# A change to a kernel

A Trainium2 kernel in raw Bass. Each change is traced through the code before it is run; then its result is given, and at the end why.

## The inputs

From the reference program:

~~~python
kernel_name = 'mk_adaln_d2_jaxref_r8_ba14d4'
~~~

The reference program's inputs, by name, type and shape:

~~~text
L0_attn_x: float32 [32, 256, 128]
L0_attn_Wq: float32 [128, 128]
L0_attn_Wk: float32 [128, 128]
L0_attn_Wv: float32 [128, 128]
L0_attn_Wo: float32 [128, 128]
L0_attn_ln_g: float32 [128]
L0_attn_ln_b: float32 [128]
L0_attn_head_scales: float32 [8]
L0_attn_head_dirs: float32 [8, 3]
L0_ffn_gate_w: bfloat16 [32, 128]
L0_ffn_bias: float32 [32]
L0_ffn_W1: bfloat16 [32, 128, 64]
L0_ffn_W3: bfloat16 [32, 128, 64]
L0_ffn_W2: bfloat16 [32, 64, 128]
L0_ffn_sw1: bfloat16 [64, 128]
L0_ffn_sw3: bfloat16 [64, 128]
L0_ffn_sw2: bfloat16 [128, 64]
L0_c: float32 [32, 128]
L0_wmod: float32 [128, 768]
L1_attn_Wk: float32 [128, 128]
L1_attn_bk: float32 [128]
L1_attn_Wq: float32 [128, 128]
L1_attn_bq: float32 [128]
L1_attn_Wv: float32 [128, 128]
L1_attn_bv: float32 [128]
L1_attn_Wbeta: float32 [16, 128]
L1_attn_bbeta: float32 [16]
L1_attn_conv_k: float32 [128, 4]
L1_attn_conv_q: float32 [128, 4]
L1_attn_conv_v: float32 [128, 4]
L1_attn_rms_w: float32 [8]
L1_attn_Wout: float32 [128, 128]
L1_attn_bout: float32 [128]
L1_ffn_norm_scale: float32 [128]
L1_ffn_w_router: float32 [8, 128]
L1_ffn_w_up: float32 [8, 704, 128]
L1_ffn_w_down: float32 [8, 128, 352]
L1_c: float32 [32, 128]
L1_wmod: float32 [128, 768]
~~~

## The kernel

This version passes the check below. Parts that the changes do not touch are left out, as marked.

~~~python
from contextlib import ExitStack
import numpy as np
import concourse.bass as bass
from concourse import mybir
F32 = mybir.dt.float32
BF16 = mybir.dt.bfloat16
U32 = mybir.dt.uint32
ALU = mybir.AluOpType
ACT = mybir.ActivationFunctionType
AX = mybir.AxisListType
B, T, D = 32, 256, 128
N = B * T
LN_EPS = 1e-5
RMS_EPS = 1e-6
CH = 512
NCH = N // CH
BPC = CH // T
H0, DH0 = 8, 16
GROUPS, PER = 2, 4
SLOT = 32
# ... lines 21 to 29 left out
def constants():
# ... lines 31 to 33 left out
    f["ident"] = np.eye(128)
    f["center"] = np.eye(128) - 1.0 / 128
    f["mean"] = np.full((128, 128), 1.0 / 128)
# ... lines 37 to 57 left out
    f["before"] = p[:, None] < p[None, :]
# ... lines 59 to 83 left out
class Scope(ExitStack):
# ... lines 85 to 87 left out
    def sb(self, name, shape, dt=F32):
        return self.enter_context(self.nc.sbuf_tensor(f"{self.name}_{name}", shape, dt))
    def ps(self, name, shape=(128, 512), dt=F32):
        return self.enter_context(self.nc.psum_tensor(f"{self.name}_{name}", list(shape), dt))
    def sems(self, names, tag=""):
        made = {n: self.nc.alloc_semaphore(f"{self.name}_{n}{tag}") for n in names.split()}
        self.taken += made.values()
        return Named(made)
# ... lines 96 to 102 left out
def setup_phase(nc, dram, g):
    with Scope(nc, "setup") as s:
# ... lines 105 to 110 left out
        ps = s.ps("mod", (128, 2, 6, B))
        k = s.sems("tables_in tab_bf weights_in silu_done mod_done mod_read raw_gates abs_done sign_done sign_scaled")
# ... lines 113 to 127 left out
        def _(pe):
            pe.wait_ge(k.silu_done, 1)
            for layer in range(2):
                for j in range(6):
                    last = nc.tensor.matmul(ps[:, layer, j, :], wmod[:, layer, 128 * j:128 * j + 128],
# ... lines 133 to 135 left out
        def _(dve):
# ... lines 137 to 139 left out
            nc.vector.tensor_copy(g.mod[:, :, :, :], ps[:, :, :, :]).then_inc(k.mod_read, 1)
            dve.wait_ge(k.mod_read, 1)
            for layer in range(2):
                for half in range(2):
                    nc.vector.tensor_scalar(g.mod[:, layer, 3 * half + 1, :], g.mod[:, layer, 3 * half + 1, :],
                                            1.0, None, ALU.add)
                    gate = g.mod[:, layer, 3 * half + 2, :]
# ... lines 147 to 154 left out
            for layer in range(2):
                for half in range(2):
                    nc.vector.scalar_tensor_tensor(g.mod[:, layer, 3 * half + 2, :], absv[:, layer, half, :], 0.25,
                                                   sign[:, layer, half, :], ALU.max, ALU.mult)
RC = CH // SLOT
class Rstd:
    STEPS = 3
    MAGIC = float(0x5F3759DF)
    def __init__(self, s, name, count=RC, parts=True, room=None):
        if room is not None:
            self.turned, self.out = room[0].rearrange("p (n i) -> p n i", i=SLOT), room[1]
        elif parts:
            self.turned = s.sb(f"{name}_turned", [128, count, SLOT])
            self.out = s.sb(f"{name}_out", [128, count * SLOT])
        self.v = s.sb(f"{name}_v", [128, count])
        self.y = s.sb(f"{name}_y", [128, count])
        self.t = s.sb(f"{name}_t", [128, count])
        self.count = count
        s.sems(f"{name}_turn {name}_v {name}_guess {name}_newton {name}_out")
        self.turn_done, self.v_done, self.guess_done, self.newton_done, self.out_done = s.taken[-5:]
    def run(self, nc, dve, psum, eps, it):
        run_roots(nc, dve, [self], [psum], eps, it)
    def root(self, nc, dve, it):
        newton_roots(nc, dve, [self], it)
def run_roots(nc, dve, group, psums, eps, it, made=None):
    for n, (r, psum) in enumerate(zip(group, psums)):
        if made:
            dve.wait_ge(made[n], it + 1)
        nc.vector.transpose(r.turned[:, :, :].rearrange("p n i -> p (n i)"), psum).then_inc(r.turn_done, 1)
    for r in group:
        dve.wait_ge(r.turn_done, it + 1)
        nc.vector.tensor_scalar(r.v[:, :], r.turned[:, :, 0], eps, None, ALU.add).then_inc(r.v_done, 1)
    for r in group:
        dve.wait_ge(r.v_done, it + 1)
    newton_roots(nc, dve, group, it)
    for r in group:
        nc.vector.transpose(r.out[:, :].rearrange("p (n i) -> p n i", i=SLOT),
                            r.y[:, :, None].to_broadcast([128, r.count, SLOT])).then_inc(r.out_done, 1)
    for r in group:
        dve.wait_ge(r.out_done, it + 1)
def newton_roots(nc, dve, group, it):
    for r in group:
        nc.vector.tensor_scalar(r.y[:, :].bitcast(mybir.dt.int32), r.v[:, :].bitcast(mybir.dt.int32),
                                -0.5, Rstd.MAGIC, ALU.mult, ALU.add).then_inc(r.guess_done, 1)
    for n in range(Rstd.STEPS):
        before = 3 * Rstd.STEPS * it + 3 * n
        for r in group:
            if n == 0:
                dve.wait_ge(r.guess_done, it + 1)
            else:
                dve.wait_ge(r.newton_done, before)
            nc.vector.scalar_tensor_tensor(r.t[:, :], r.y[:, :], -0.5, r.y[:, :], ALU.mult, ALU.mult)\
                .then_inc(r.newton_done, 1)
        for r in group:
            dve.wait_ge(r.newton_done, before + 1)
            nc.vector.tensor_tensor(r.t[:, :], r.t[:, :], r.v[:, :], ALU.mult).then_inc(r.newton_done, 1)
        for r in group:
            dve.wait_ge(r.newton_done, before + 2)
            nc.vector.scalar_tensor_tensor(r.y[:, :], r.t[:, :], 1.5, r.y[:, :], ALU.add, ALU.mult)\
                .then_inc(r.newton_done, 1)
    for r in group:
# ... lines 216 to 362 stand in the diff
ROW_OFF = [SLOT * n * (n + 1) // 2 for n in range(KB + 1)]
EARLY_OFF = [SLOT * n * (n - 1) // 2 for n in range(KB + 1)]
def attention_phase(nc, dram, g):
    with Scope(nc, "attn") as s:
        w = s.sb("w", [128, 5, GROUPS, 128])
        wo = s.sb("wo", [128, GROUPS, 128])
        dirs = s.sb("dirs", [128, 2, GROUPS, 128])
        hs = s.sb("hs", [128, GROUPS])
        share = s.sb("share", [128, 2, GROUPS])
        tq = s.sb("tq", [128, 2, GROUPS, T])
        tk = s.sb("tk", [128, 2, GROUPS, T])
        q = s.sb("q", [128, 2, GROUPS, T])
        kk = s.sb("k", [128, 2, GROUPS, T])
        q_diag = s.sb("q_diag", [128, GROUPS, KB, PER, SLOT])
        v_rows = s.sb("v_rows", [128, GROUPS * KB, SLOT])
        v_diag = s.sb("v_diag", [128, GROUPS * KB, PER, SLOT])
        geo_rows = s.sb("geo_rows", [128, 2, T])
        less_qp = s.sb("less_qp", [128, T])
        run_max = s.sb("run_max", [128, T])
        run_min = s.sb("run_min", [128, T])
        geo_cols = s.sb("geo_cols", [128, 2, 2, KB, SLOT])
        kp_wide = s.sb("kp_wide", [128, 2, GROUPS, KB, SLOT])
        geo_own = s.sb("geo_own", [128, 2, GROUPS, KB, SLOT])
        mx = s.sb("mx", [128, GROUPS, KB])
        p_att = s.sb("p_att", [128, GROUPS, ROW_OFF[KB]])
        p_geo = s.sb("p_geo", [128, GROUPS, EARLY_OFF[KB]])
        p_own = s.sb("p_own", [128, GROUPS, KB, SLOT])
        PITCH = T + SLOT
        turned = s.sb("turned", [128, 2, GROUPS, KB * PITCH])
# ... lines 392 to 396 left out
        score = [s.ps(f"score{i}") for i in range(BANKS)]
        F = [s.ps(f"front{i}") for i in range(3)]
        O = [s.ps(f"out{i}") for i in range(2)]
        k = s.sems("w_in cleared ones share_ready q_made qr_made k_made kr_made v_made q_row k_row kp_made"
# ... lines 401 to 403 left out
        by_bank = [s.sems("scored max_read att_exp", n) for n in range(BANKS)]
        by_group = [s.sems("q_diag geo_exp att_turned geo_turned att_weighed geo_weighed", gr) for gr in range(GROUPS)]
        block = s.block()
        tokens = lambda b: bass.ds(b * T, T)
# ... lines 408 to 422 left out
        def _(pe):
# ... lines 424 to 426 left out
            def project(out, n, b, sem):
                for gr in range(GROUPS):
                    last = nc.tensor.matmul(out[:, gr * T:(gr + 1) * T], w[:, n, gr, :], g.xnT[:, tokens(b)],
# ... lines 430 to 493 left out
            def step(b, par, ahead):
# ... lines 495 to 497 left out
                if ahead:
                    front_qk(b + 1)
                scores(b, par, 1)
                if ahead:
# ... lines 502 to 504 left out
                if ahead:
# ... lines 506 to 508 left out
                if not ahead:
# ... lines 510 to 512 left out
        def _(act):
            act.wait_ge(k.cleared, 3)
            def geo_exps(b, par, gr):
# ... lines 516 to 518 left out
                for n in range(1, KB):
                    nc.scalar.activation(p_geo[:, gr, EARLY_OFF[n]:EARLY_OFF[n + 1]],
                                         kp_wide[:, par, gr, 0:n, :].rearrange("p n i -> p (n i)"), ACT.Exp,
                                         scale=geo_cols[:, par, 0, n, gr:gr + 1], bias=geo_cols[:, par, 1, n, gr:gr + 1])
                act.wait_ge(k.geo_own, 3 * (b + 1))
                nc.scalar.activation(p_own[:, gr], geo_own[:, par, gr], ACT.Exp).then_inc(by_group[gr].geo_exp, 1)
            def att_exps(b, gr):
                act.wait_ge(by_group[gr].att_turned, b)
                for bank in range(BANKS):
                    act.wait_ge(by_bank[bank].max_read, GROUPS * b + gr + 1)
                    for n, (at, c, size) in KEYS_AT.items():
                        if at == bank:
                            last = nc.scalar.activation(p_att[:, gr, ROW_OFF[n]:ROW_OFF[n + 1]],
                                                        score[at][:, c:c + SLOT * (n + 1)], ACT.Exp, bias=mx[:, gr, n:n + 1])
                    last.then_inc(by_bank[bank].att_exp, 1)
            def front(b, par):
# ... lines 535 to 537 left out
                nc.scalar.activation(geo_rows[:, :, :].rearrange("p s t -> p (s t)"), F[2][:, :], ACT.Copy)\
# ... lines 539 to 541 left out
                nc.scalar.activation(less_qp[:, :], F[2][:, 0:T], ACT.Copy, scale=-1.0).then_inc(k.less_qp, 1)
                act.wait_ge(k.kp_made, b + 1)
                nc.scalar.activation(kp_wide[:, par].rearrange("p g n i -> p (g n i)"), F[0][:, :], ACT.Copy)\
                    .then_inc(k.kp_copied, 1)
            def step(b, par, ahead):
# ... lines 547 to 550 left out
                if ahead:
                    ahead(b + 1, 1 - par)
            steps(act, front, step)
        @block.vector
        def _(dve):
# ... lines 556 to 649 left out
            def add(b):
                dve.wait_ge(k.out_made, b + 1)
                x = g.xT[:, tokens(b)]
                nc.vector.scalar_tensor_tensor(x, F[2][:, 0:T], g.mod[:, 0, 2, bass.ds(b, 1)], x, ALU.mult, ALU.add)\
# ... lines 654 to 660 left out
            def step(b, par, ahead):
# ... lines 662 to 664 left out
                if ahead:
# ... lines 666 to 668 left out
                if ahead:
                    front_k(b + 1)
                turn_geo(b, 0)
                if ahead:
                    front_v(b + 1)
                turn_att(b, 1)
                if ahead:
                    front_extremes(b + 1)
                turn_geo(b, 1)
                if ahead:
                    front_cols(b + 1, 1 - par)
                outputs(b)
                if not ahead:
# ... lines 682 to 684 left out
        def _(pool):
            def diagonal(out, rows, mask, count, size):
                return nc.gpsimd.tensor_tensor(out, rows[:, :, None, :].to_broadcast([128, count, PER, size]),
# ... lines 688 to 730 left out
            def step(b, par, ahead):
                if ahead:
                    ahead(b + 1, 1 - par)
            pool.wait_ge(k.ones, PER)
            steps(pool, front, step)
class Chain:
    def __init__(self, eng, sem, per, it):
        self.eng, self.sem, self.per, self.it, self.n = eng, sem, per, it, 0
    def __call__(self, ins, wait=True):
# ... lines 740 to 742 left out
        if wait:
            self.done()
    def done(self):
        self.eng.wait_ge(self.sem, self.per * self.it + self.n)
TILES = CH // 128
ROW = D + E0
def route_phase(nc, dram, g):
    CHOICES = TILES * K0
    with Scope(nc, "route") as s:
        gate_w = s.sb("gate_w", [128, E0], BF16)
        gate_wf = s.sb("gate_wf", [128, E0])
        bias = s.sb("bias", [128, E0])
# ... lines 755 to 759 left out
        before = s.sb("before", [128, 128], BF16)
# ... lines 761 to 763 left out
        sq = s.sb("sq", [128, PAR, CH])
        unit = s.sb("unit", [128, PAR, CH])
        h2 = s.sb("h2", [128, PAR, CH])
        rows = s.sb("rows", [128, PAR, TILES, ROW])
# ... lines 768 to 787 left out
        rstd = [Rstd(s, f"rstd{par}") for par in range(PAR)]
        slots_ps, turned = s.ps("slots_ps"), s.ps("turned")
        bank = [[s.ps(f"bank{n}{par}") for n in range(3)] for par in range(PAR)]
        mid, up1, shared, var, up3, small = ([bank[par][n] for par in range(PAR)] for n in (0, 0, 0, 1, 1, 2))
        c = s.sems("w_in zeroed consts cleared zero_out rows_read counted slots_done held tail")
        k = [s.sems("rows_out centered squared var unit modulated logits up1 up3 turned score sig1 mask counted"
                    " route spread hid_part hid shared_made x_done slots_added", par) for par in range(PAR)]
        block = s.block()
        STEPS = 2 * TILES + 11 + CHOICES
        LAST = NCH // PAR - 1
        cols = lambda i, par: bass.ds(i * (PAR * CH) + par * CH, CH)
        both = range(PAR)
        @block.sync
        def _(sp):
            sp.dma_start(gate_w[:, :], dram["gate_w"]).then_inc(c.w_in, 16)
            sp.dma_start(bias[:, :], dram["gate_bias"].to_broadcast([128, E0])).then_inc(c.w_in, 16)
# ... lines 804 to 807 left out
            for i in range(5):
                sp.dma_start(acc[:, i * 13 * D:(i + 1) * 13 * D], zero[:, :]).then_inc(c.zero_out, 16)
            sp.dma_start(g.rows[N:N + CAP, :], zero[:, 0:ROW]).then_inc(c.zero_out, 16)
            for i in range(0, NCH // PAR):
                for par in both:
                    sp.wait_ge(c.rows_read, PAR * i + par + 1)
                    sp.wait_ge(k[par].route, STEPS * i + 2 * TILES + 9)
                    sp.dma_start(g.rows[cols(i, par), :].rearrange("(r p) c -> p r c", p=128), rows[:, par])\
                        .then_inc(k[par].rows_out, 16)
            for par in both:
                sp.wait_ge(k[par].rows_out, 16 * (NCH // PAR))
            sp.wait_ge(c.zero_out, 16 * 6)
        @block.tensor
        def _(pe):
            pe.wait_ge(c.consts, 5)
            nc.tensor.matmul(slots_ps[:, 0:3 * E0], zero_bf[:, :], zero_bf[:, 0:3 * E0], start=True, stop=False)
            def norm(i):
                for par in both:
                    pe.wait_ge(k[par].x_done, i)
                    nc.tensor.matmul(mid[par][:, :], g.t("center"), g.xT[:, cols(i, par)], start=True, stop=True)\
                        .then_inc(k[par].centered, 1)
                for par in both:
                    pe.wait_ge(k[par].squared, i + 1)
                    nc.tensor.matmul(var[par][:, :], g.t("mean"), sq[:, par, :], start=True, stop=True)\
                        .then_inc(k[par].var, 1)
            def up_and_turn(i):
                for par in both:
                    pe.wait_ge(k[par].modulated, i + 1)
# ... lines 836 to 851 left out
            def count(i):
                for par in both:
                    pe.wait_ge(k[par].route, STEPS * i + 2 * TILES + 4)
# ... lines 855 to 866 left out
            def add_slots(i):
                for par in both:
                    pe.wait_ge(k[par].route, STEPS * (i + 1))
# ... lines 870 to 888 left out
        def _(act):
            def modulate(i):
                for par in both:
                    act.wait_ge(k[par].centered, i + 1)
                    nc.scalar.activation(sq[:, par, :], mid[par][:, :], ACT.Square).then_inc(k[par].squared, 1)
                for par in both:
                    act.wait_ge(k[par].unit, i + 1)
                    act.wait_ge(k[par].turned, i)
                    for j in range(BPC):
                        b = i * (PAR * BPC) + par * BPC + j
                        last = nc.scalar.activation(h2[:, par, j * T:(j + 1) * T], unit[:, par, j * T:(j + 1) * T],
                                                    ACT.Identity, scale=g.mod[:, 0, 4, bass.ds(b, 1)],
                                                    bias=g.mod[:, 0, 3, bass.ds(b, 1)])
                    last.then_inc(k[par].modulated, 1)
# ... lines 903 to 923 left out
        def _(dve):
# ... lines 925 to 927 left out
            nc.vector.tensor_copy(before[:, :], g.t("before")).then_inc(c.consts, 1)
# ... lines 929 to 939 left out
            def norm(i):
                run_roots(nc, dve, rstd, [var[par][:, :] for par in both], LN_EPS, i, [k[par].var for par in both])
                for par in both:
                    nc.vector.tensor_tensor(unit[:, par, :], mid[par][:, :], rstd[par].out[:, :], ALU.mult)\
                        .then_inc(k[par].unit, 1)
            def choose(i):
                then = [Chain(dve, k[par].route, STEPS, i) for par in both]
                for par in both:
                    dve.wait_ge(k[par].score, i + 1)
                    then[par](nc.vector.tensor_tensor(biased[:, par], score[:, par], per_tile(bias), ALU.add), wait=False)
# ... lines 950 to 1053 left out
        def _(pool):
            wide = lambda ap: ap.to_broadcast([128, CHOICES, E0])
            for i in range(0, NCH // PAR):
                for par in both:
                    pool.wait_ge(k[par].slots_added, i)
                    pool.wait_ge(k[par].route, STEPS * i + 2 * TILES + 4)
# ... lines 1060 to 1068 left out
def experts_phase(nc, dram, g):
    with Scope(nc, "exp") as s:
# ... lines 1071 to 1074 left out
        rows = s.sb("rows", [128, E0 * ROW])
# ... lines 1076 to 1081 left out
        ps = [[s.ps(f"{n}{par}") for n in ("x", "up", "h", "down")] for par in range(PAR)]
        PART = 8
        w = s.sems("w_in padded w13 w2 added")
        gathered = [s.sems("gathered", q).gathered for q in range(E0 // PART)]
        k = [s.sems("staged turned x_copied up sig part hid h_turned h_copied down y", par) for par in range(PAR)]
# ... lines 1087 to 1092 left out
        def _(pool):
# ... lines 1094 to 1099 left out
            for e in range(E0):
# ... lines 1101 to 1105 left out
                nc.gpsimd.indirect_dma_start(g.acc, bass.IndirectOffsetOnAxis(g.slot_token[:, e:e + 1], 0),
                                             y[:, e * D:(e + 1) * D], None, compute_op=ALU.add).then_inc(w.added, 16)
            pool.wait_ge(w.added, 16 * E0)
        @block.tensor
        def _(pe):
            pe.wait_ge(w.w13, 1)
            pe.wait_ge(w.w2, 1)
            for i in range(0, E0 // PAR):
                for par in range(PAR):
                    pe.wait_ge(k[par].staged, i + 1)
                    nc.tensor.transpose(ps[par][0][:, 0:128], xg[:, par, :], g.t("ident")).then_inc(k[par].turned, 1)
                for par in range(PAR):
                    pe.wait_ge(k[par].x_copied, i + 1)
                    nc.tensor.matmul(ps[par][1][:, 0:2 * I0], xgT[:, par, :], w13[:, bass.ds(i * PAR + par, 1), :]
                                     .rearrange("p e i -> p (e i)"), start=True, stop=True).then_inc(k[par].up, 1)
                for par in range(PAR):
                    pe.wait_ge(k[par].hid, i + 1)
                    nc.tensor.transpose(ps[par][2][:, 0:128], hid[:, par, :], g.t("ident")).then_inc(k[par].h_turned, 1)
# ... lines 1124 to 1128 left out
        def _(act):
            act.wait_ge(w.w_in, 32)
            nc.scalar.activation(w2[:, :, :], w2_bf[:, :, :], ACT.Copy).then_inc(w.w2, 1)
            for i in range(0, E0 // PAR):
                for par in range(PAR):
                    act.wait_ge(k[par].turned, i + 1)
                    nc.scalar.activation(xgT[:, par, :], ps[par][0][:, 0:128], ACT.Copy).then_inc(k[par].x_copied, 1)
                for par in range(PAR):
                    act.wait_ge(k[par].up, i + 1)
                    nc.scalar.activation(sig[:, par, :], ps[par][1][:, 0:I0], ACT.Sigmoid).then_inc(k[par].sig, 1)
                for par in range(PAR):
                    act.wait_ge(k[par].h_turned, i + 1)
                    nc.scalar.activation(hidT[:, par, :], ps[par][2][0:I0, 0:128], ACT.Copy).then_inc(k[par].h_copied, 1)
# ... lines 1142 to 1167 left out
GT = 8
def project_phase(nc, dram, g):
    LEAD = CONV - 1
    HEADS_IN_BLOCK = SLOT // DH1
    ROOTS = 2 * RC * HEADS_IN_BLOCK
    with Scope(nc, "proj") as s:
# ... lines 1174 to 1176 left out
        bias = s.sb("bias", [128, 4])
        taps = s.sb("taps", [128, 3, CONV])
        last_bias = s.sb("last_bias", [128, 3])
        rows = s.sb("rows", [128, PAR, TILES, D])
        unit = s.sb("unit", [128, PAR, CH])
# ... lines 1182 to 1188 left out
        rstd = [Rstd(s, f"rstd{par}", room=(sq2[:, par, 0, :], sq2[:, par, 1, :])) for par in range(PAR)]
        root = [Rstd(s, f"root{par}", ROOTS, parts=False) for par in range(PAR)]
        bank = [[s.ps(f"bank{i}{par}") for i in range(4)] for par in range(PAR)]
        turned, var, mid, made, sums = ([bank[par][0] for par in range(PAR)], [bank[par][0] for par in range(PAR)],
                                        [bank[par][1] for par in range(PAR)], bank,
                                        [bank[par][0:2] for par in range(PAR)])
        c = s.sems("w_in wide zeroed")
        k = [s.sems("rows_in turned x_added x_out centered squared var unit modulated made0 made1 made2 made3"
# ... lines 1197 to 1201 left out
        LAST = NCH // PAR - 1
        cols = lambda i, par: bass.ds(i * (PAR * CH) + par * CH, CH)
        both = range(PAR)
# ... lines 1205 to 1219 left out
        def _(pe):
            pe.wait_ge(c.wide, 2)
            def turn(i):
                for par in both:
                    pe.wait_ge(k[par].rows_in, 16 * (i + 1))
                    pe.wait_ge(k[par].padded0, i)
                    for r in range(TILES):
                        last = nc.tensor.transpose(turned[par][:, 128 * r:128 * r + 128], rows[:, par, r, :], g.t("ident"))
                    last.then_inc(k[par].turned, 1)
            def center(i):
# ... lines 1230 to 1232 left out
                    nc.tensor.matmul(mid[par][:, :], g.t("center"), g.xT[:, cols(i, par)], start=True, stop=True)\
# ... lines 1234 to 1237 left out
                    nc.tensor.matmul(var[par][:, :], g.t("mean"), unit[:, par, :], start=True, stop=True)\
# ... lines 1239 to 1268 left out
        def _(act):
# ... lines 1270 to 1277 left out
            def modulate(i):
                for par in both:
                    act.wait_ge(k[par].unit, i + 1)
                    act.wait_ge(k[par].made3, i)
                    for j in range(BPC):
                        b = i * (PAR * BPC) + par * BPC + j
                        last = nc.scalar.activation(h3[:, par, j * T:(j + 1) * T], unit[:, par, j * T:(j + 1) * T],
                                                    ACT.Identity, scale=g.mod[:, 1, 1, bass.ds(b, 1)],
                                                    bias=g.mod[:, 1, 0, bass.ds(b, 1)])
                    last.then_inc(k[par].modulated, 1)
            def pads(i):
                for n in range(3):
                    for par in both:
# ... lines 1291 to 1295 left out
                        nc.scalar.activation(conv[:, par, n, :], made[par][n][:, :], ACT.Identity, scale=taps[:, n, LEAD:CONV],
                                             bias=last_bias[:, n:n + 1])\
# ... lines 1298 to 1329 left out
        def _(dve):
# ... lines 1331 to 1343 left out
            def norm(i):
                run_roots(nc, dve, rstd, [var[par][:, :] for par in both], LN_EPS, i, [k[par].var for par in both])
                for par in both:
                    nc.vector.tensor_tensor(unit[:, par, :], mid[par][:, :], rstd[par].out[:, :], ALU.mult)\
                        .then_inc(k[par].unit, 1)
# ... lines 1349 to 1359 left out
            def scale(i):
# ... lines 1361 to 1365 left out
                STEPS = 5
# ... lines 1367 to 1435 left out
def delta_phase(nc, dram, g):
# ... lines 1437 to 1439 left out
    BODY = 2 * GT
    BODIES = T // BODY
    QUAD = 4
# ... lines 1443 to 1445 left out
    with Scope(nc, "delta") as s:
# ... lines 1447 to 1462 left out
        def by_token(x, first, count):
# ... lines 1464 to 1466 left out
        def some(h):
# ... lines 1468 to 1527 left out
        def _(act):
            def rates(i, group):
# ... lines 1530 to 1532 left out
                first = BODY * i + GT * group
                nc.scalar.activation(b_ps[group % 2][:, 0:GT * B].rearrange("p (t b) -> p t b", b=B),
                                     by_token(g.bT, first, GT), ACT.Copy).then_inc(k.b_in, 1)
            def own_values(i, group, d):
# ... lines 1537 to 1539 left out
                first = BODY * i + GT * group
                ins = nc.scalar.activation(v_own[:, group % 2, d], by_token(g.vT, first, GT), ACT.Copy,
                                           scale=g.t("less_own")[:, d:d + 1])
                if d == DH1 - 1:
                    ins.then_inc(k.v_in, 1)
            def scale(i, t):
# ... lines 1546 to 1550 left out
                nc.scalar.activation(sW[:, t % 4, :], W[:, t % 4].rearrange("p d b -> p (d b)"), ACT.Copy,
                                     scale=g.t("step")[:, bass.ds(step, 1)]).then_inc(k.scaled, 1)
# ... lines 1553 to 1582 left out
        def _(dve):
# ... lines 1584 to 1625 left out
            def body(i):
                for pp in range(8):
                    pair = 8 * i + pp
                    before = (i, pp - 1) if pp else (i - 1, 7)
# ... lines 1630 to 1643 left out
        def _(pool):
# ... lines 1645 to 1651 left out
            def body(i):
                for t in range(BODY):
# ... lines 1654 to 1660 left out
                    if t % QUAD == QUAD - 1:
# ... lines 1662 to 1665 left out
                        first = t // QUAD % 2 * QUAD
# ... lines 1667 to 1670 left out
def mix_phase(nc, dram, g):
    HEADS_IN_BLOCK = SLOT // DH1
    with Scope(nc, "mix") as s:
# ... lines 1674 to 1676 left out
        sq = s.sb("sq", [128, PAR, 3, CH])
        ms = s.sb("ms", [128, PAR, RC, SLOT])
        scale = s.sb("scale", [128, PAR, CH])
        on = s.sb("on", [128, PAR, CH])
        mixed = s.sb("mixed", [128, PAR, CH])
        unit = s.sb("unit", [128, PAR, CH])
        h4 = s.sb("h4", [128, PAR, CH])
        xn = s.sb("xn", [128, PAR, CH])
        rows = s.sb("rows", [128, PAR, TILES, D])
        before = s.sb("before", [128, 128], BF16)
# ... lines 1687 to 1700 left out
        rstd = [[Rstd(s, f"rstd{i}{par}") for par in range(PAR)] for i in range(2)]
        bank = [[s.ps(f"bank{i}{par}") for i in range(4)] for par in range(PAR)]
        heads, out_ps, mid, var, rms, logits, turned = ([bank[par][n] for par in range(PAR)] for n in (0, 1, 0, 1, 2, 3, 2))
# ... lines 1704 to 1708 left out
        STEPS = 2 * TILES + 9
        LAST = NCH // PAR - 1
        PLACED = 2 * TILES + 4
        cols = lambda i, par: bass.ds(i * (PAR * CH) + par * CH, CH)
        both = range(PAR)
# ... lines 1714 to 1726 left out
        def _(pe):
# ... lines 1728 to 1741 left out
            def center(i):
                for par in both:
                    pe.wait_ge(k[par].x_added, i + 1)
                    nc.tensor.matmul(mid[par][:, :], g.t("center"), g.keptT[:, cols(i, par)], start=True, stop=True)\
# ... lines 1746 to 1749 left out
                    nc.tensor.matmul(var[par][:, :], g.t("mean"), sq[:, par, 1, :], start=True, stop=True)\
# ... lines 1751 to 1755 left out
                    nc.tensor.matmul(rms[par][:, :], g.t("mean"), sq[:, par, 2, :], start=True, stop=True)\
# ... lines 1757 to 1803 left out
        def _(act):
# ... lines 1805 to 1819 left out
            def modulate(i):
                for par in both:
                    act.wait_ge(k[par].unit, i + 1)
                    act.wait_ge(k[par].skipped, i)
                    for j in range(BPC):
                        b = i * (PAR * BPC) + par * BPC + j
                        last = nc.scalar.activation(h4[:, par, j * T:(j + 1) * T], unit[:, par, j * T:(j + 1) * T],
                                                    ACT.Identity, scale=g.mod[:, 1, 4, bass.ds(b, 1)],
                                                    bias=g.mod[:, 1, 3, bass.ds(b, 1)])
                    last.then_inc(k[par].modulated, 1)
                for par in both:
                    act.wait_ge(k[par].modulated, i + 1)
                    nc.scalar.activation(sq[:, par, 2, :], h4[:, par, :], ACT.Square).then_inc(k[par].sq2, 1)
# ... lines 1833 to 1869 left out
            nc.vector.tensor_copy(before[:, :], g.t("before")).then_inc(c.consts, 1)
# ... lines 1871 to 2011 left out
def dispatch_phase(nc, dram, g):
# ... lines 2013 to 2015 left out
    with Scope(nc, "disp") as s:
# ... lines 2017 to 2035 left out
        ps = s.ps("held_ps")
# ... lines 2037 to 2117 left out
        x_ps, val_ps, gate_ps, y_ps = ([s.ps(f"{n}{par}") for par in range(2)] for n in ("x", "val", "gate", "y"))
# ... lines 2119 to 2177 left out
            def turn(i, u):
                par = u % 2
                pe.wait_ge(ring[u].gathered, 16 * (i + 1))
                if (read := since(i, u, 2)) is not None:
                    pe.wait_ge(k[par].x_copied, read)
                nc.tensor.transpose(x_ps[par][:, 0:128], xg[:, u, :], g.t("ident")).then_inc(k[par].turned, 1)
# ... lines 2184 to 2217 left out
            def copy_x(i, u):
                par = u % 2
                act.wait_ge(k[par].turned, nth(i, u) + 1)
                if (used := since(i, u, 4)) is not None:
                    act.wait_ge(k[par].val, used)
                nc.scalar.activation(xgT[:, u % 4, :], x_ps[par][:, 0:128], ACT.Copy).then_inc(k[par].x_copied, 1)
# ... lines 2224 to 2261 left out
        rows = s.sb("rows", [128, PAR, K1, TILES, D])
# ... lines 2263 to 2265 left out
        done = s.sb("done", [128, PAR, TILES, D])
        by_channel = [s.ps(f"by_channel{par}") for par in range(PAR)]
# ... lines 2268 to 2271 left out
        cols = lambda i, par, first=0: bass.ds(i * (PAR * CH) + par * CH + first, CH)
        both = range(PAR)
# ... lines 2274 to 2289 left out
                        last = nc.tensor.transpose(by_channel[par][:, 128 * r:128 * r + 128], mixed[:, par, r, :], g.t("ident"))
# ... lines 2291 to 2350 left out
    turn = np.concatenate([np.arange(half, DH0), np.arange(half)])
    turned = lambda w: w.reshape(H0, DH0, D)[:, turn].reshape(D, D)
# ... lines 2353 to 2355 left out
    rows = np.zeros((GROUPS, PER, SLOT, PER, SLOT), np.float32)
# ... lines 2357 to 2383 left out
    cols, nf = table_columns(f)
# ... lines 2385 to 2389 left out
        def t(name):
            if name in cols:
                return g.tab[:, cols[name][0]:cols[name][1]]
            return g.tab_bf[:, cols_bf[name][0]:cols_bf[name][1]]
        g.t = t
        g.mod = ctx.enter_context(nc.sbuf_tensor("mod", [128, 2, 6, B], F32))
        g.xT = ctx.enter_context(nc.sbuf_tensor("xT", [128, N], F32))
        g.xnT = ctx.enter_context(nc.sbuf_tensor("xnT", [128, N], F32))
        g.slot_token = ctx.enter_context(nc.sbuf_tensor("slot_token", [128, E0], U32))
        g.rows = nc.dram_tensor("rows", (N + CAP, ROW), F32, kind="Internal").ap()
# ... lines 2400 to 2432 left out
    dram = {name[3:]: nc.dram_tensor(name, a.shape, mybir.dt.from_np(a.dtype), kind="ExternalInput").ap()
            for name, a in arrays.items()}
# ... lines 2435 to 2437 left out
~~~

## The check

Each version is built for the chip and then run in the instruction-level simulator with its race detector on. The run must end, and the outputs must be finite and agree with the reference within bounds. A version can fail by a data race, a semaphore race, a deadlock, NaN or inf, wrong values, a read of memory that it has not written, or a refusal by the build. The simulator fills memory that was never written with NaN and refuses most reads of bytes that still belong to an earlier tile.

## Change 1, to the kernel above

~~~diff
--- before.py
+++ after.py
@@ -216,147 +216,211 @@
         dve.wait_ge(r.newton_done, 3 * Rstd.STEPS * (it + 1))
 PAR = 2
 def load_phase(nc, dram, g):
+    SIDE = PAR * TILES
+    LAST = NCH // PAR - 1
+    STEPS = 3
+    ROOT = 3 * STEPS
     with Scope(nc, "load") as s:
-        rows = s.sb("rows", [128, PAR, CH // 128, D])
-        sq = s.sb("sq", [128, PAR, 2, CH])
-        unit = s.sb("unit", [128, PAR, CH])
-        h = s.sb("h", [128, PAR, CH])
-        unit2 = s.sb("unit2", [128, PAR, CH])
+        rows = s.sb("rows", [128, 4, PAR, TILES, D])
+        unit = s.sb("unit", [128, PAR, TILES, D])
+        h = s.sb("h", [128, 3, PAR, CH])
+        unit2 = s.sb("unit2", [128, PAR, TILES, D])
         ln = s.sb("ln", [128, 2])
-        rstd = [[Rstd(s, f"rstd{i}{par}") for i in range(2)] for par in range(PAR)]
-        mid = [[s.ps(f"mid{i}{par}") for i in range(2)] for par in range(PAR)]
-        var = [[s.ps(f"var{i}{par}") for i in range(2)] for par in range(PAR)]
-        turned = [var[par][0] for par in range(PAR)]
-        ln_in = s.sems("ln_in").ln_in
-        k = [s.sems("rows_in turned x_copied centered0 centered1 squared0 squared1 var0 var1"
-                    " unit modulated passed unit2 xn", par) for par in range(PAR)]
+        stats = s.sb("stats", [128, 2 * SIDE, 6])
+        moments = s.sb("moments", [128, 2 * SIDE, 2])
+        v = s.sb("v", [128, 2 * SIDE])
+        t = s.sb("t", [128, 2 * SIDE])
+        y = s.sb("y", [128, 2, 2 * SIDE])
+        shift = s.sb("shift", [128, 2, 2 * SIDE])
+        x_ps = [s.ps(f"x{par}") for par in range(PAR)]
+        channel = [s.ps(f"channel{par}") for par in range(PAR)]
+        token = [s.ps(f"token{par}") for par in range(PAR)]
+        channel2 = [s.ps(f"channel2{par}") for par in range(PAR)]
+        c = s.sems("ln_in stats moments v guess newton shift")
+        k = [s.sems("rows_in0 rows_in1 rows_in2 rows_in3 unit by_channel modulated by_token unit2 by_channel2 xn x_turned passed", par) for par in range(PAR)]
         block = s.block()
         x_rows = dram["x"].rearrange("b t c -> (b t) c")
         cols = lambda i, par: bass.ds(i * (PAR * CH) + par * CH, CH)
+        both = range(PAR)
+        batch = lambda i, par, j: i * (PAR * BPC) + par * BPC + j
+        def rows_in(i, par):
+            return (k[par].rows_in0, k[par].rows_in1, k[par].rows_in2, k[par].rows_in3)[i % 4]
         @block.sync
         def _(sp):
-            sp.dma_start(ln[:, :], dram["ln"]).then_inc(ln_in, 16)
-            for i in range(0, NCH // PAR):
-                for par in range(PAR):
-                    sp.wait_ge(k[par].turned, i)
-                    sp.dma_start(rows[:, par], x_rows[cols(i, par), :].rearrange("(r p) c -> p r c", p=128))\
-                        .then_inc(k[par].rows_in, 16)
+            for i in range(0, LAST + 1):
+                for par in both:
+                    if i > 3:
+                        sp.wait_ge(k[par].unit, i - 3)
+                        sp.wait_ge(k[par].x_turned, i - 3)
+                    sp.dma_start(rows[:, i % 4, par], x_rows[cols(i, par), :].rearrange("(r p) c -> p r c", p=128))\
+                        .then_inc(rows_in(i, par), 16)
+                if i == 0:
+                    sp.dma_start(ln[:, :], dram["ln"]).then_inc(c.ln_in, 16)
         @block.tensor
         def _(pe):
-            def turn(i):
-                for par in range(PAR):
-                    pe.wait_ge(k[par].rows_in, 16 * (i + 1))
-                    pe.wait_ge(k[par].unit, i)
-                    for r in range(CH // 128):
-                        last = nc.tensor.transpose(turned[par][:, 128 * r:128 * r + 128], rows[:, par, r, :], g.t("ident"))
-                    last.then_inc(k[par].turned, 1)
-            def center0(i):
-                for par in range(PAR):
-                    pe.wait_ge(k[par].x_copied, i + 1)
-                    nc.tensor.matmul(mid[par][0][:, :], g.t("center"), g.xT[:, cols(i, par)], start=True, stop=True)\
-                        .then_inc(k[par].centered0, 1)
-            def var0(i):
-                for par in range(PAR):
-                    pe.wait_ge(k[par].squared0, i + 1)
-                    nc.tensor.matmul(var[par][0][:, :], g.t("mean"), sq[:, par, 0, :], start=True, stop=True)\
-                        .then_inc(k[par].var0, 1)
-            def center1(i):
-                for par in range(PAR):
+            def turn_x(i):
+                for par in both:
+                    pe.wait_ge(rows_in(i, par), 16 * (i // 4 + 1))
+                    if i > 0:
+                        pe.wait_ge(k[par].passed, i)
+                    for r in range(TILES):
+                        last = nc.tensor.transpose(x_ps[par][:, 128 * r:128 * r + 128], rows[:, i % 4, par, r, :], g.t("ident"))
+                    last.then_inc(k[par].x_turned, 1)
+            def channels(i):
+                for par in both:
+                    pe.wait_ge(k[par].unit, i + 1)
+                    if i > 0:
+                        pe.wait_ge(k[par].modulated, i)
+                    for r in range(TILES):
+                        last = nc.tensor.transpose(channel[par][:, 128 * r:128 * r + 128], unit[:, par, r, :], g.t("ident"))
+                    last.then_inc(k[par].by_channel, 1)
+            def tokens(i):
+                for par in both:
                     pe.wait_ge(k[par].modulated, i + 1)
-                    pe.wait_ge(k[par].unit2, i)
-                    nc.tensor.matmul(mid[par][1][:, :], g.t("center"), h[:, par, :], start=True, stop=True)\
-                        .then_inc(k[par].centered1, 1)
-            def var1(i):
-                for par in range(PAR):
-                    pe.wait_ge(k[par].squared1, i + 1)
-                    nc.tensor.matmul(var[par][1][:, :], g.t("mean"), sq[:, par, 1, :], start=True, stop=True)\
-                        .then_inc(k[par].var1, 1)
-            turn(0)
-            center0(0)
-            var0(0)
-            for i in range(0, NCH // PAR - 1):
-                turn(i + 1)
-                center1(i)
-                center0(i + 1)
-                var1(i)
-                var0(i + 1)
-            center1(NCH // PAR - 1)
-            var1(NCH // PAR - 1)
+                    if i > 0:
+                        pe.wait_ge(k[par].unit2, i)
+                    for r in range(TILES):
+                        last = nc.tensor.transpose(token[par][:, 128 * r:128 * r + 128],
+                                                   h[:, i % 3, par, 128 * r:128 * r + 128], g.t("ident"))
+                    last.then_inc(k[par].by_token, 1)
+            def channels2(i):
+                for par in both:
+                    pe.wait_ge(k[par].unit2, i + 1)
+                    if i > 0:
+                        pe.wait_ge(k[par].xn, i)
+                    for r in range(TILES):
+                        last = nc.tensor.transpose(channel2[par][:, 128 * r:128 * r + 128], unit2[:, par, r, :], g.t("ident"))
+                    last.then_inc(k[par].by_channel2, 1)
+            turn_x(0)
+            channels(0)
+            tokens(0)
+            channels(1)
+            for i in range(0, LAST + 1):
+                if i < LAST:
+                    tokens(i + 1)
+                    turn_x(i + 1)
+                channels2(i)
+                if i + 2 <= LAST:
+                    channels(i + 2)
         @block.scalar
         def _(act):
-            act.wait_ge(ln_in, 16)
-            def copy_x(i):
-                for par in range(PAR):
-                    act.wait_ge(k[par].turned, i + 1)
-                    nc.scalar.activation(g.xT[:, cols(i, par)], turned[par][:, :], ACT.Copy).then_inc(k[par].x_copied, 1)
-            def square0(i):
-                for par in range(PAR):
-                    act.wait_ge(k[par].centered0, i + 1)
-                    nc.scalar.activation(sq[:, par, 0, :], mid[par][0][:, :], ACT.Square).then_inc(k[par].squared0, 1)
+            def norm(i, run, first):
+                act.wait_ge(c.shift, run + 1)
+                for par in both:
+                    act.wait_ge(rows_in(i, par), 16 * (i // 4 + 1))
+                    if i > 0:
+                        act.wait_ge(k[par].by_channel, i)
+                    for r in range(TILES):
+                        j = first + par * TILES + r
+                        last = nc.scalar.activation(unit[:, par, r, :], rows[:, i % 4, par, r, :], ACT.Identity,
+                                                    scale=y[:, run % 2, j:j + 1], bias=shift[:, run % 2, j:j + 1])
+                    last.then_inc(k[par].unit, 1)
             def modulate(i):
-                for par in range(PAR):
-                    act.wait_ge(k[par].unit, i + 1)
-                    act.wait_ge(k[par].centered1, i)
-                    act.wait_ge(k[par].passed, i)
+                for par in both:
+                    act.wait_ge(k[par].by_channel, i + 1)
+                    if i > 2:
+                        act.wait_ge(k[par].by_token, i - 2)
+                        act.wait_ge(k[par].passed, i - 2)
                     for j in range(BPC):
-                        b = i * (PAR * BPC) + par * BPC + j
-                        last = nc.scalar.activation(h[:, par, j * T:(j + 1) * T], unit[:, par, j * T:(j + 1) * T],
+                        b = batch(i, par, j)
+                        last = nc.scalar.activation(h[:, i % 3, par, j * T:(j + 1) * T], channel[par][:, j * T:(j + 1) * T],
                                                     ACT.Identity, scale=g.mod[:, 0, 1, bass.ds(b, 1)],
                                                     bias=g.mod[:, 0, 0, bass.ds(b, 1)])
                     last.then_inc(k[par].modulated, 1)
-            def square1(i):
-                for par in range(PAR):
-                    act.wait_ge(k[par].centered1, i + 1)
-                    nc.scalar.activation(sq[:, par, 1, :], mid[par][1][:, :], ACT.Square).then_inc(k[par].squared1, 1)
+            def norm2(i):
+                run = i + 1
+                act.wait_ge(c.shift, run + 1)
+                for par in both:
+                    act.wait_ge(k[par].by_token, i + 1)
+                    if i > 0:
+                        act.wait_ge(k[par].by_channel2, i)
+                    for r in range(TILES):
+                        j = SIDE + par * TILES + r
+                        last = nc.scalar.activation(unit2[:, par, r, :], token[par][:, 128 * r:128 * r + 128], ACT.Identity,
+                                                    scale=y[:, run % 2, j:j + 1], bias=shift[:, run % 2, j:j + 1])
+                    last.then_inc(k[par].unit2, 1)
             def affine(i):
-                for par in range(PAR):
-                    act.wait_ge(k[par].unit2, i + 1)
-                    nc.scalar.activation(g.xnT[:, cols(i, par)], unit2[:, par, :], ACT.Identity,
+                for par in both:
+                    act.wait_ge(k[par].by_channel2, i + 1)
+                    nc.scalar.activation(g.xnT[:, cols(i, par)], channel2[par][:, :], ACT.Identity,
                                          scale=ln[:, 0:1], bias=ln[:, 1:2]).then_inc(k[par].xn, 1)
-            copy_x(0)
-            square0(0)
+            norm(0, 0, 0)
             modulate(0)
-            for i in range(0, NCH // PAR - 1):
-                copy_x(i + 1)
-                square1(i)
-                square0(i + 1)
+            norm(1, 0, SIDE)
+            modulate(1)
+            act.wait_ge(c.ln_in, 16)
+            for i in range(0, LAST + 1):
+                norm2(i)
+                if i + 2 <= LAST:
+                    norm(i + 2, i + 1, 0)
                 affine(i)
-                modulate(i + 1)
-            square1(NCH // PAR - 1)
-            affine(NCH // PAR - 1)
+                if i + 2 <= LAST:
+                    modulate(i + 2)
         @block.vector
         def _(dve):
-            def norm0(i):
-                run_roots(nc, dve, [rstd[par][0] for par in range(PAR)], [var[par][0][:, :] for par in range(PAR)], LN_EPS, i,
-                          [k[par].var0 for par in range(PAR)])
-                for par in range(PAR):
-                    dve.wait_ge(k[par].modulated, i)
-                    nc.vector.tensor_tensor(unit[:, par, :], mid[par][0][:, :], rstd[par][0].out[:, :], ALU.mult)\
-                        .then_inc(k[par].unit, 1)
-            def norm1(i):
-                run_roots(nc, dve, [rstd[par][1] for par in range(PAR)], [var[par][1][:, :] for par in range(PAR)], LN_EPS, i,
-                          [k[par].var1 for par in range(PAR)])
-                for par in range(PAR):
-                    dve.wait_ge(k[par].xn, i)
-                    nc.vector.tensor_tensor(unit2[:, par, :], mid[par][1][:, :], rstd[par][1].out[:, :], ALU.mult)\
-                        .then_inc(k[par].unit2, 1)
+            def rows_stats(i, first):
+                for par in both:
+                    dve.wait_ge(rows_in(i, par), 16 * (i // 4 + 1))
+                    for r in range(TILES):
+                        last = nc.vector.bn_stats(stats[:, first + par * TILES + r, :], rows[:, i % 4, par, r, :])
+                last.then_inc(c.stats, 1)
+            def token_stats(i):
+                for par in both:
+                    dve.wait_ge(k[par].by_token, i + 1)
+                    for r in range(TILES):
+                        last = nc.vector.bn_stats(stats[:, SIDE + par * TILES + r, :], token[par][:, 128 * r:128 * r + 128])
+                last.then_inc(c.stats, 1)
+            def roots(run, first, done):
+                some = slice(first, 2 * SIDE)
+                dve.wait_ge(c.stats, done)
+                if run > 0:
+                    dve.wait_ge(c.shift, run)
+                for j in range(first, 2 * SIDE):
+                    last = nc.vector.bn_aggr(moments[:, j, :], stats[:, j, :])
+                last.then_inc(c.moments, 1)
+                dve.wait_ge(c.moments, run + 1)
+                nc.vector.tensor_scalar(v[:, some], moments[:, some, 1], LN_EPS, None, ALU.add).then_inc(c.v, 1)
+                dve.wait_ge(c.v, run + 1)
+                if run > 1:
+                    for par in both:
+                        dve.wait_ge(k[par].unit, min(run + 1, LAST + 1))
+                        dve.wait_ge(k[par].unit2, run - 1)
+                root = y[:, run % 2, some]
+                nc.vector.tensor_scalar(root.bitcast(mybir.dt.int32), v[:, some].bitcast(mybir.dt.int32),
+                                        -0.5, Rstd.MAGIC, ALU.mult, ALU.add).then_inc(c.guess, 1)
+                dve.wait_ge(c.guess, run + 1)
+                for n in range(STEPS):
+                    before = ROOT * run + 3 * n
+                    if before:
+                        dve.wait_ge(c.newton, before)
+                    nc.vector.scalar_tensor_tensor(t[:, some], root, -0.5, root, ALU.mult, ALU.mult).then_inc(c.newton, 1)
+                    dve.wait_ge(c.newton, before + 1)
+                    nc.vector.tensor_tensor(t[:, some], t[:, some], v[:, some], ALU.mult).then_inc(c.newton, 1)
+                    dve.wait_ge(c.newton, before + 2)
+                    nc.vector.scalar_tensor_tensor(root, t[:, some], 1.5, root, ALU.add, ALU.mult).then_inc(c.newton, 1)
+                dve.wait_ge(c.newton, ROOT * (run + 1))
+                nc.vector.scalar_tensor_tensor(shift[:, run % 2, some], moments[:, some, 0], -1.0, root, ALU.mult, ALU.mult)\
+                    .then_inc(c.shift, 1)
             def pass_on(i):
-                for par in range(PAR):
-                    dve.wait_ge(k[par].centered0, i + 1)
+                for par in both:
                     dve.wait_ge(k[par].modulated, i + 1)
+                    dve.wait_ge(k[par].x_turned, i + 1)
                     for j in range(BPC):
-                        b = i * (PAR * BPC) + par * BPC + j
-                        x = g.xT[:, bass.ds(b * T, T)]
-                        last = nc.vector.scalar_tensor_tensor(x, h[:, par, j * T:(j + 1) * T], g.mod[:, 0, 2, bass.ds(b, 1)], x,
+                        b = batch(i, par, j)
+                        last = nc.vector.scalar_tensor_tensor(g.xT[:, bass.ds(b * T, T)], h[:, i % 3, par, j * T:(j + 1) * T],
+                                                              g.mod[:, 0, 2, bass.ds(b, 1)], x_ps[par][:, j * T:(j + 1) * T],
                                                               ALU.mult, ALU.add)
                     last.then_inc(k[par].passed, 1)
-            norm0(0)
-            for i in range(0, NCH // PAR - 1):
-                norm1(i)
+            rows_stats(0, 0)
+            rows_stats(1, SIDE)
+            roots(0, 0, 2)
+            for i in range(0, LAST + 1):
+                ahead = i + 2 <= LAST
+                if ahead:
+                    rows_stats(i + 2, 0)
+                token_stats(i)
+                roots(i + 1, 0 if ahead else SIDE, 2 + 2 * min(i + 1, LAST - 1) + max(0, i + 1 - (LAST - 1)))
                 pass_on(i)
-                norm0(i + 1)
-            pass_on(NCH // PAR - 1)
-            norm1(NCH // PAR - 1)
 KEYS_AT = {6: (0, 0, 256), 7: (0, 256, 256), 4: (1, 0, 192), 5: (1, 192, 192), 0: (1, 384, 64), 1: (1, 448, 64),
            2: (2, 0, 128), 3: (2, 128, 128)}
 BANKS = 3
~~~

### Trace

1. The diff, in order.
   - Constants: `SIDE` = 8, `LAST` = 7, `STEPS` = 3 and `ROOT` = 9.
   - SBUF: `rows` gets four slots and `h` three. `unit` and `unit2` become token-major. `stats`, `moments`, `v`, `t`, `y`, `shift` are new; `sq` and the four `Rstd` go.
   - PSUM: `x`, `channel`, `token`, `channel2`, two banks each.
   - Semaphores: seven in `c`, thirteen per `par` in `k`, with four `rows_in` among them.
   - Sync: loads into slot `i % 4`, with `ln` loaded after the first pair.
   - Tensor: four transpose stages replace the center and mean matmuls.
   - Scalar: `norm`, `modulate`, `norm2`, `affine`.
   - Vector: `bn_stats`, `bn_aggr`, a shared Newton root, `pass_on`.

2. Space and names. PSUM needs 4 × 2 = 8 banks of 512 fp32, exactly what exists, and setup's scope has closed. SBUF per partition: rows 16 KiB, unit 4, h 12, unit2 4, plus small tiles. The removed set was 24 KiB of tiles plus 16 KiB in `Rstd`, so the total falls. Semaphores go from 49 to 33. `by_channel` + par and `by_channel2` + par give distinct names, as do `channel1` and `channel20`. A tensor and a semaphore both named `load_v` repeats the pattern inside `Rstd`, where `_v` names both kinds. `TILES` is set at module level before the function is called.

3. Operands. All transposes are fp32 [128,128] into fp32 columns of one bank. `bn_stats` reads 128 elements and writes 6; `bn_aggr` reads 6 and writes 2. `pass_on` has one PSUM tensor input, `x_ps`, and `h` in SBUF, which respects the Trainium skill's PSUM limit of one PSUM tensor input for a VectorE instruction. Its output is SBUF. Nothing here touches PSUM from GpSimd or DMA.

4. Arithmetic. A row tile holds token p and channels along the free axis, so statistics over 128 channels are mean and variance per token. `shift` = mean × -1 × root, and the activation gives x·root − mean·root. Transposing gives channel-major data, where `g.mod` is a per-partition scale. The second norm does the same on the transpose of `h`, then transposes back for `ln`. `pass_on` computes h·gate + x, with x now in `x_ps` rather than `g.xT`. The result agrees with the old formula.

5. Counts on `c.stats`. Before the loop two increments; `roots(0, 0, 2)` matches. At i = 0 two more: 4, and the formula gives 2 + 2 = 4. At i = 5: 14 and 2 + 12 = 14. At i = 6 only `token_stats`: 15, formula 2 + 12 + 1 = 15. At i = 7: 16, formula 16. Run 7 and run 8 use `first` = 8, and their consumers are only `norm2(6)` and `norm2(7)`, which read the second half.

6. Are Vector's own read-after-write pairs covered? `c.stats`, `c.moments`, `c.v`, `c.guess`, `c.newton` each get a wait before the next read. The Newton count per run is 9: `before` = 9·run + 3n. `moments` is overwritten only after `dve.wait_ge(c.shift, run)`, which proves its last reader finished. `stats[0:8]` is rewritten by `rows_stats(i + 2)` after `roots(i)` has waited on `c.moments`. `v` and `t` are rewritten after the previous run's final Newton wait.

7. Can `y[:, run % 2]` be overwritten under a reader? Run r is read by `norm(r + 1)` and `norm2(r − 1)`; run 0 also by `norm(0)`. Run 2 reuses run 0: it waits `unit` ≥ 3 and `unit2` ≥ 1, beyond the needed `unit` ≥ 2. Run 5 reuses run 3, read by `norm(4)` and `norm2(2)`: waits are 6 and 4. Run 8 reuses run 6, read by `norm(7)` and `norm2(5)`: waits are 8 and 7. `shift` is written later than the same waits. Closed for both arrays.

8. Do these stronger waits close a cycle? Run i + 1 on Vector waits for `norm(i + 1)`, which Scalar issues in trip i − 1 after `norm2(i − 1)`. That needs `c.shift` ≥ i + 1, given by `roots(i)` in Vector's trip i − 1. `norm(i + 1)` also needs `by_channel` ≥ i + 1, from `channels(i)` in Tensor's trip i − 2. Before that Tensor needs `passed` ≥ i − 1, from Vector's trip i − 2. Every dependency points backwards.

9. Tensor's middle trip, i = 3: `tokens(4)` needs `modulated` ≥ 5 and `unit2` ≥ 4. `modulate(4)` is in Scalar's trip 2, and `norm2(3)` needs run 4, which Vector reaches with `unit` ≥ 5 from `norm(4)` in Scalar's trip 2. `affine(2)` precedes `modulate(4)` and needs `channels2(2)`, in Tensor's trip 2. `turn_x(4)` needs `passed` ≥ 4, from `pass_on(3)`, which needs `x_turned` ≥ 4 from trip 2. It advances.

10. Start and end. `turn_x(0)` and `roots(0)` need only loads; `norm(0)`, `channels(0)`, `modulate(0)`, `tokens(0)`, `norm(1)`, `channels(1)`, `modulate(1)` follow. `norm(1)` waits `by_channel` ≥ 1, met. At the last trip Tensor has only `channels2(7)` and Scalar `norm2(7)` then `affine(7)`; Vector's run 8 waits `unit` ≥ 8, already reached in Scalar's trip 5.

11. Reused buffers. `rows` slot 0 at i = 4 waits `unit` ≥ 1 and `x_turned` ≥ 1; the Vector statistics read precedes `norm(0)` through `c.shift`. `h` slot 0 at i = 3 waits `by_token` ≥ 1 and `passed` ≥ 1. `unit` waits `by_channel`, `unit2` waits `by_channel2`, `channel` waits `modulated`, `channel2` waits `xn`, and `x_ps` waits `passed`.

12. The `token` bank has three engines. `token_stats(i)` reads after `by_token`; `norm2(i)` reads only after `c.shift` ≥ i + 2, which follows those statistics. `tokens(i + 1)` writes after `unit2` ≥ i + 1. No two engines overlap there. The skill's PSUM page counts read against read as a collision too, and this chain excludes it.

13. DMA semaphores. Each slot and `par` has its own, and a load in slot i % 4 is issued only after the previous one was consumed, so 16·(i // 4 + 1) has one meaning. `ln` has its own semaphore, waited before the first `affine`. Removed waits on `x_copied` have no reader left, since nothing reads `g.xT` in this phase.

14. Forecast: a pass. The riskiest new access is the double-buffered `y`/`shift` rewrite while Scalar still reads; `dve.wait_ge(k[par].unit, min(run + 1, LAST + 1))` with its `unit2` partner closes it. The residual doubt lies in the build's treatment of the new statistics operands.

Verdict before the run: it passes the check (chance of passing: 90 in 100).

### Result

The version passed the check.

## Why change 1 passed

A near version failed with a semaphore race:

~~~text
SemaphoreRace: DVE (I-857) waits for semaphore $107 load_rows_in0 >= 16, which can be met by SP (I-136) (incremented it to 16) and also by SP (I-141) (incremented it to 48): on hardware the wait may pass after either.
~~~

From that version to this one:

~~~diff
--- before.py
+++ after.py
@@ -238,5 +238,5 @@
         channel2 = [s.ps(f"channel2{par}") for par in range(PAR)]
         c = s.sems("ln_in stats moments v guess newton shift")
-        k = [s.sems("rows_in unit by_channel modulated by_token unit2 by_channel2 xn x_turned passed", par) for par in range(PAR)]
+        k = [s.sems("rows_in0 rows_in1 rows_in2 rows_in3 unit by_channel modulated by_token unit2 by_channel2 xn x_turned passed", par) for par in range(PAR)]
         block = s.block()
         x_rows = dram["x"].rearrange("b t c -> (b t) c")
@@ -244,4 +244,6 @@
         both = range(PAR)
         batch = lambda i, par, j: i * (PAR * BPC) + par * BPC + j
+        def rows_in(i, par):
+            return (k[par].rows_in0, k[par].rows_in1, k[par].rows_in2, k[par].rows_in3)[i % 4]
         @block.sync
         def _(sp):
@@ -252,5 +254,5 @@
                         sp.wait_ge(k[par].x_turned, i - 3)
                     sp.dma_start(rows[:, i % 4, par], x_rows[cols(i, par), :].rearrange("(r p) c -> p r c", p=128))\
-                        .then_inc(k[par].rows_in, 16)
+                        .then_inc(rows_in(i, par), 16)
                 if i == 0:
                     sp.dma_start(ln[:, :], dram["ln"]).then_inc(c.ln_in, 16)
@@ -259,5 +261,5 @@
             def turn_x(i):
                 for par in both:
-                    pe.wait_ge(k[par].rows_in, 16 * (i + 1))
+                    pe.wait_ge(rows_in(i, par), 16 * (i // 4 + 1))
                     if i > 0:
                         pe.wait_ge(k[par].passed, i)
@@ -306,5 +308,5 @@
                 act.wait_ge(c.shift, run + 1)
                 for par in both:
-                    act.wait_ge(k[par].rows_in, 16 * (i + 1))
+                    act.wait_ge(rows_in(i, par), 16 * (i // 4 + 1))
                     if i > 0:
                         act.wait_ge(k[par].by_channel, i)
@@ -359,5 +361,5 @@
             def rows_stats(i, first):
                 for par in both:
-                    dve.wait_ge(k[par].rows_in, 16 * (i + 1))
+                    dve.wait_ge(rows_in(i, par), 16 * (i // 4 + 1))
                     for r in range(TILES):
                         last = nc.vector.bn_stats(stats[:, first + par * TILES + r, :], rows[:, i % 4, par, r, :])
~~~

The easiest break is the load prefetch. `if i > 3:` lets Sync issue the loads for trips 0 to 3 with no wait, so four DMAs per `par` can be in flight together.

In the near version all four added 16 to one `rows_in`. Vector's `rows_stats` waited for `16 * (i + 1)`. The message says the wait for 16 can be met by I-136, which brought the count to 16, and also by I-141, which brought it to 48. These values fit the first and third loads of `par` 0.

The deciding rule is in the message and in the Trainium skill's DMA page. Increments of one DMA come from engines that finish independently, so a later load's increments can fill an earlier load's count; the page asks for one semaphore per in-flight slot.

Here `rows_in(i, par)` picks one of four semaphores by `i % 4`, the same index as the buffer slot. The next load on that semaphore, at i + 4, is held by `sp.wait_ge(k[par].unit, i - 3)` and `sp.wait_ge(k[par].x_turned, i - 3)`. At i = 4 both need 1. `norm(0)` and `turn_x(0)` reach it only after waiting for 16 on slot 0, and `norm(0)` follows `c.shift`, hence the statistics read. So 16 means load 0 and 32 means load 4.

The trace in hindsight. The forecast was right. Step 13 decided it: one semaphore per slot and `par`, with the next load held until the slot was consumed. Step 11 supplies the waits behind it, `unit` ≥ 1 and `x_turned` ≥ 1 at i = 4.

Step 14 ranks the `y`/`shift` rewrite as riskiest, while the near run broke at the load semaphores. Step 13 does not say why one shared counter would fail. The doubt left in step 14 about the `bn_stats` and `bn_aggr` operands is settled for the build and the simulator; a chip was not run.

To carry over. When a change deepens a DMA prefetch, count the loads in flight on each semaphore: each in-flight slot that is waited for separately needs its own, and where the loads on that semaphore are waited for one by one, the next must be issued only when the previous one is known to have landed; a load that reuses a slot must also be ordered after the slot's consumption.
